# A change to a kernel

A Trainium2 kernel in raw Bass. Each change is traced through the code before it is run; then its result is given, and at the end why.

## The inputs

The reference program's inputs, by name, type and shape:

~~~text
x: float32 [6250, 256]
src: int32 [100000]
dst: int32 [100000]
edge_attr_64: float32 [100000, 64]
edge_type_16: int32 [100000]
edge_weight1: float32 [100000, 1]
L0_gnn_weight: float32 [16, 256, 256]
L0_gnn_gate_weight: float32 [16, 256, 1]
L1_gnn_W: float32 [256, 256]
L1_gnn_b: float32 [256]
L2_gnn_W1: float32 [320, 256]
L2_gnn_b1: float32 [256]
L2_gnn_W2: float32 [256, 256]
L2_gnn_b2: float32 [256]
L2_gnn_Wg: float32 [320, 256]
L2_gnn_bg: float32 [256]
L2_gnn_gamma: float32 [256]
L2_gnn_beta: float32 [256]
L3_gnn_W0: float32 [256, 256]
L3_gnn_b0: float32 [256]
L3_gnn_g0: float32 [256]
L3_gnn_beta0: float32 [256]
L3_gnn_W1: float32 [256, 256]
L3_gnn_b1: float32 [256]
L3_gnn_g1: float32 [256]
L3_gnn_beta1: float32 [256]
~~~

## The kernel

This version passes the check below. Parts that the changes do not touch are left out, as marked.

~~~python
from contextlib import ExitStack
import concourse.bass as bass
from concourse import mybir
ALU = mybir.AluOpType
ACT = mybir.ActivationFunctionType
F32 = mybir.dt.float32
I32 = mybir.dt.int32
R32 = mybir.dt.float32r
P = 128
N, D = 6250, 256
E, DE, R = 100000, 64, 16
KC = D // P
NB = 50
FULL = N // P
TAIL = N - FULL * P
EPP = 125
EPT = E // EPP
USED = FULL + 1
TILES = 832
SLOTS = TILES * P
U = 8
BODY = 2 * U
CH = 4
RING = BODY // CH
TURNS = TILES // BODY
SC = 16
SCHUNKS = EPT // SC
RW = 6
SW = 3
MS = 4
SUM_LAG = 4
LOW_LAG = 4
LATE = 16
AW = D + 1
EPS = 1e-5
TB = 7
assert TILES * P >= E + USED * (P - 1) and TILES % BODY == 0 and EPT % (2 * SC) == 0
class Chain:
    def __init__(self, eng, sem):
        self.eng, self.sem, self.base, self.n = eng, sem, 0, 0
    def step(self, ins):
        ins.then_inc(self.sem, 1)
        self.n += 1
    def wait(self):
        self.eng.wait_ge(self.sem, self.base + self.n)
    def enter(self, i, per):
        self.outer, self.per = self.base + self.n, per
        self.base, self.n = self.outer + i * per, 0
    def leave(self, turns):
        assert self.n == self.per, (self.n, self.per)
        self.base, self.n = self.outer + turns * self.per, 0
def program(nc, x, src, dst, edge_attr, edge_type, edge_weight, w_rel, w_gate, w_l1, b_l1,
            w1, b1, w2, b2, wg, bg, gamma, beta, w_a, b_a, g_a, be_a, w_b, b_b, g_b, be_b, out):
    ctx = ExitStack()
    with ctx:
        def sb(name, shape, dt=F32):
            return ctx.enter_context(nc.sbuf_tensor(name, shape, dt))
        def sem(name):
            return ctx.enter_context(nc.semaphore(name))
        t_rel = nc.dram_tensor("t_rel", (NB * P * R, D), F32).ap()
        t_h = nc.dram_tensor("t_h", (NB * P, D), F32).ap()
        t_pg = nc.dram_tensor("t_pg", (NB * P, 2 * D), F32).ap()
        t_x3 = nc.dram_tensor("t_x3", (NB * P, D), F32).ap()
        t_y1 = nc.dram_tensor("t_y1", (NB * P, D), F32).ap()
        r_dst = nc.dram_tensor("r_dst", (SLOTS, RW), I32).ap()
        r_src = nc.dram_tensor("r_src", (SLOTS, SW), I32).ap()
        d_tb = nc.dram_tensor("d_tb", (3, TB * P), I32).ap()
        d_tf = nc.dram_tensor("d_tf", (1, TB * P), F32).ap()
        X = sb("X", [P, NB, D])
        acc = sb("acc", [P, NB, AW])
        accf = acc[:, :, :].rearrange("p b w -> p (b w)")
        wrel = accf[:, 0:KC * R * D].rearrange("p (c n) -> p c n", c=KC)
# ... lines 73 to 78 left out
        G = arena[:, :].rearrange("p (s n) -> p s n", s=U)
# ... lines 80 to 82 left out
        scat = sb("scat", [EPP, 2, SC * RW], I32)
# ... lines 84 to 95 left out
        blks = sb("blks", [P, 8, 64])
        blki = sb("blki", [P, 64], I32)
        tbf = sb("tbf", [P, 4, TB])
        tbi = sb("tbi", [P, 3, TB], I32)
# ... lines 100 to 105 left out
        wgate = sb("wgate", [P, KC, R])
# ... lines 107 to 124 left out
        st = sb("st", [P, 2, 2 * D])
# ... lines 126 to 133 left out
        ts, sg = (early[:, k * 2 * D:(k + 1) * 2 * D].rearrange("p (s n) -> p s n", s=2) for k in range(2))
        attrT = sb("attrT", [P, 2, P], R32)
        HTh, HTl = sb("HTh", [P, 2, KC, P], R32), sb("HTl", [P, 2, KC, P], R32)
        gs, msg = xs, st[:, :, :].rearrange("p s n -> p (s n)").rearrange("p (s n) -> p s n", s=MS)
        mh, ml = sb("mh", [P, MS, D], R32), sb("ml", [P, MS, D], R32)
        ps = [ctx.enter_context(nc.psum_tensor(f"ps{i}", [P, 512], F32)) for i in range(8)]
        s_ld = {k: sem("ld_" + k) for k in ("edges", "x", "wrel", "wgate", "parts", "late")}
        xpad = sem("xpad")
        consts = sem("consts")
        tmpl_ready, prefilled = sem("tmpl_ready"), sem("prefilled")
        v_sem, a_sem = sem("v_chain"), sem("a_chain")
        raw_used = sem("raw_used")
        counted, based = sem("counted"), sem("based")
        slots_ready = [sem(f"slots_ready{k}") for k in range(2)]
        scratch_free = sem("scratch_free")
        v_branch = sem("v_branch")
        listed = sem("listed")
        tb_ready, tb_stored, tb_back = sem("tb_ready"), sem("tb_stored"), sem("tb_back")
        scat_in = [[sem(f"scat_in{k}{i}") for i in range(2)] for k in range(2)]
        scattered = [[sem(f"scattered{k}{i}") for i in range(2)] for k in range(2)]
        went_on = sem("went_on")
# ... lines 155 to 173 left out
        HALF = {0: 0, 1: 1, 2: 0, 3: 1, 4: 1}
        VIEW = [r_dst.rearrange("(p t) w -> p (t w)", p=P), r_src.rearrange("(p t) w -> p (t w)", p=P)]
        WORDS = [RW, SW]
        PER = [16 * CH if HALF[L] == 0 else 16 for L in range(5)]
        BEFORE = [TURNS * sum(PER[:L]) for L in range(5)]
        def X_(b):
            return X[:, bass.ds(b, 1), :].rearrange("p a w -> p (a w)")
        def acc_(b, w=D):
            return acc[:, bass.ds(b, 1), 0:w].rearrange("p a w -> p (a w)")
        @block.sync
        def _(sp):
            def load(name, dst_ap, src_ap):
                sp.dma_start(dst_ap, src_ap).then_inc(s_ld[name], 16)
            for L in range(5):
                sp.sem_inc(done[L], BODY)
# ... lines 189 to 210 left out
            for view, t, w in ((VIEW[0], tmpl, RW), (VIEW[1], tmpls, SW)):
                for k in range(4):
                    n_rep = TILES // U // 4
                    sp.dma_start(view[:, k * n_rep * U * w:(k + 1) * n_rep * U * w].rearrange("p (a w) -> p a w", a=n_rep),
                                 t[:, :].unsqueeze(1).broadcast_to([P, n_rep, U * w])).then_inc(prefilled, 16)
            for h in range(2):
                for k, w in enumerate((w1, wg)):
                    load("parts", st[h * DE:(h + 1) * DE, 0, k * D:(k + 1) * D], w[D:D + DE, :])
            load("parts", st[:, 1, :].rearrange("p (c o) -> p c o", c=KC), w2.rearrange("(c p) o -> p c o", p=P))
            sp.wait_ge(b2_clear, 1)
            for r in (0, 32):
                load("parts", b2w[r:r + 1, :], b2.rearrange("(a d) -> a d", a=1))
            load("late", wl1[:, :, :], w_l1.rearrange("(c p) o -> p c o", p=P))
            load("late", bpg[:, 0:D], b1.partition_broadcast(P))
            load("late", bpg[:, D:2 * D], bg.partition_broadcast(P))
            def scatter_chunks(k):
                sp.wait_ge(slots_ready[k], 1)
                rw = WORDS[k]
                big = (recd, recs[0:EPP])[k].rearrange("p t w -> p (t w)")
                for par in range(2):
                    if k == 0:
                        sp.wait_ge(scattered[1][par], 16 * SC * (SCHUNKS // 2))
                    sp.dma_start(scat[:, par, 0:SC * rw], big[:, par * SC * rw:(par + 1) * SC * rw])\
                      .then_inc(scat_in[k][par], 16)
                with sp.Fori(1, SCHUNKS // 2) as c:
                    for par in range(2):
                        sp.wait_ge(scattered[k][par], c * (16 * SC))
                        sp.dma_start(scat[:, par, 0:SC * rw], big[:, bass.ds((c * 2 + par) * (SC * rw), SC * rw)])\
                          .then_inc(scat_in[k][par], 16)
                for par in range(2):
                    sp.wait_ge(scattered[k][par], 16 * SC * (SCHUNKS // 2))
            def tile_tables():
                sp.wait_ge(tb_ready, 1)
                for k in range(3):
                    sp.dma_start(d_tb[k, :].rearrange("(p j) -> p j", p=P), tbi[:, k, :]).then_inc(tb_stored, 16)
                sp.dma_start(d_tf[0, :].rearrange("(p j) -> p j", p=P), tbf[:, 3, :]).then_inc(tb_stored, 16)
                sp.wait_ge(tb_stored, 64)
                for k in range(3):
                    sp.dma_start(tbrow[:, k, :], d_tb[k:k + 1, 0:TILES]).then_inc(tb_back, 16)
                sp.dma_start(node0[:, :], d_tf[0, 0:TILES].partition_broadcast(P)).then_inc(tb_back, 16)
            first_regs = [sp.alloc_register(f"first{j}") for j in range(BODY)]
            def record_chunks(L, features=False):
                k = HALF[L]
                w = CH * WORDS[k]
                with sp.Fori(0, TURNS) as c:
                    if k == 0:
                        sp.load(first_regs, tbrow[0:1, 2, bass.ds(c * BODY, BODY)])
                    for q_ in range(RING):
                        sp.wait_ge(done[L], c * BODY + (q_ + 1) * CH)
                        if k == 1:
                            sp.dma_start(rec[:, q_ * w:(q_ + 1) * w], VIEW[k][:, bass.ds((c * RING + q_) * w, w)])\
                              .then_inc(rec_in[q_], 16)
                            continue
                        tiles = range(q_ * CH, (q_ + 1) * CH)
                        firsts = [sp.snap(first_regs[j], min_val=0, max_val=SLOTS - P) for j in tiles]
                        for j, first_ in zip(tiles, firsts):
                            sp.dma_start(rec[:, j * RW:(j + 1) * RW], r_dst[bass.ds(first_, P), :])\
                              .then_inc(rec_in[q_], 16)
                        if features:
                            for j, first_ in zip(tiles, firsts):
                                sp.dma_start(attr[:, j, :], edge_attr[bass.ds(first_, P), :])\
                                  .then_inc(attr_in[q_], 16)
            def store_blocks(L, table, buf, ready, credits):
                with sp.Fori(0, NB // 2) as c:
                    for par in range(2):
                        sp.wait_ge(ready, c * 2 + par + (1 + credits))
                        sp.dma_start(table[bass.ds((c * 2 + par) * P, P), :], buf[par])\
                          .then_inc(n[L][f"sto{par}"], 16)
            tile_tables()
            sp.wait_ge(tb_back, 64)
            in_order = sp.value_load(flagi[0:1, 0:1], min_val=0, max_val=1)
            sp.wait_ge(prefilled, 16 * 8)
            with sp.If(in_order == 1):
                sp.dma_start(r_dst[0:E, :].rearrange("(p t) w -> p (t w)", p=EPP), recd.rearrange("p t w -> p (t w)"))\
                  .then_inc(listed, 16)
                sp.wait_ge(listed, 16)
            scatter_chunks(1)
            with sp.If(in_order == 0):
                scatter_chunks(0)
            for name, a in (("b_l1", b_l1), ("gamma", gamma), ("beta", beta), ("b_a", b_a), ("g_a", g_a),
                            ("be_a", be_a), ("b_b", b_b), ("g_b", g_b), ("be_b", be_b)):
                load("late", rows[name][:, :], a.partition_broadcast(P))
            for a, b in ((wab[:, 0], w_a), (wab[:, 1], w_b), (wpg[:, :, 0:D], w1[0:D, :]), (wpg[:, :, D:2 * D], wg[0:D, :])):
                load("late", a, b.rearrange("(c p) o -> p c o", p=P))
            record_chunks(0)
            store_blocks(0, t_h, [st[:, par, 0:D] for par in range(2)], n[0]["st"], 2)
            record_chunks(1)
            store_blocks(1, t_pg, [st[:, par, :] for par in range(2)], n[1]["st"], 2)
            with sp.If(in_order == 1):
                record_chunks(2, features=True)
            with sp.Else():
                record_chunks(2)
            store_blocks(2, t_x3, [xs[:, par, :] for par in range(2)], n[2]["xs"], 0)
            record_chunks(3)
            store_blocks(3, t_y1, [st[:, par, 0:D] for par in range(2)], n[3]["ys"], 2)
            record_chunks(4)
            sp.wait_ge(n[4]["mm"], NB + 2)
            with sp.Fori(0, NB // 2) as c:
                for par in range(2):
                    sp.wait_ge(x3_used, c * 2 + par + 1)
                    sp.dma_start(xs[:, par, :], t_x3[bass.ds((c * 2 + par) * P, P), :]).then_inc(x3_in[par], 16)
            with sp.Fori(0, FULL // 2) as c:
                for par in range(2):
                    sp.wait_ge(out_ready, c * 2 + par + 1)
                    sp.dma_start(out[bass.ds((c * 2 + par) * P, P), :], st[:, par, 0:D]).then_inc(n[4][f"sto{par}"], 16)
            sp.wait_ge(out_ready, FULL + 1)
            sp.dma_start(out[FULL * P:N, :], st[0:TAIL, 0, 0:D]).then_inc(n[4]["sto0"], 16)
            sp.wait_ge(n[4]["sto0"], 16 * (FULL // 2 + 1) + 16)
            sp.wait_ge(n[4]["sto1"], 16 * (FULL // 2) + 16)
        @block.gpsimd
        def _(pool):
# ... lines 322 to 329 left out
            pool.iota(tcol[:, :], [[1, TB]], base=0, channel_multiplier=TB,
                      allow_small_or_imprecise_dtypes=True).then_inc(consts, 1)
            pool.iota(recd[:, :, 4], [[1, EPT]], base=0, channel_multiplier=EPT).then_inc(consts, 1)
            pool.memset(recd[:, :, RW - 1], 0).then_inc(consts, 1)
            pool.memset(tmpl[:, :], 0).then_inc(consts, 1)
# ... lines 335 to 338 left out
            pool.affine_select(out=ident[:, :], in_=ident[:, :], compare_op=ALU.not_equal, fill=1.0,
                               base=0, pattern=[[-1, P]], channel_multiplier=1).then_inc(consts, 1)
            pool.affine_select(out=tri[:, :], in_=ones[:, :], compare_op=ALU.is_gt, fill=0.0,
                               base=0, pattern=[[1, P]], channel_multiplier=-1).then_inc(consts, 1)
            pool.memset(tmpl[:, :].bitcast(F32).rearrange("p (t w) -> p t w", w=RW)[:, :, 2], -1.0).then_inc(tmpl_ready, 1)
            pool.memset(tmpls[:, :].bitcast(F32).rearrange("p (t w) -> p t w", w=SW)[:, :, 1], -1.0).then_inc(tmpl_ready, 1)
            def message_low(c, jj):
                T, m = c * BODY + jj, jj % MS
                pool.wait_ge(e["mh"], T + 1)
                pool.wait_ge(done[2], T + 1 + BODY - MS)
                nc.gpsimd.tensor_tensor(ml[:, m, :], msg[:, m, :], mh[:, m, :].bitcast(F32), ALU.subtract)\
                    .then_inc(e["ml"], 1)
            def scatter(k):
                rw = WORDS[k]
                with pool.Fori(0, SCHUNKS // 2) as c:
                    for par in range(2):
                        pool.wait_ge(scat_in[k][par], c * 16 + 16)
                        pool.sem_inc(went_on, 1)
                        for j in range(SC):
                            r = scat[:, par, j * rw:(j + 1) * rw]
                            pool.indirect_dma_start(out=(r_dst, r_src)[k], in_=r, in_offset=None,
                                                    out_offset=bass.IndirectOffsetOnAxis(ap=r[:, rw - 1:rw], axis=0))\
                                .then_inc(scattered[k][par], 16)
            def gather(L, table, column, width, features=False):
                rw = WORDS[HALF[L]]
                def turn(c, first=False):
                    for j in range(BODY):
                        q_, s, r = j // CH, j % U, rec[:, j * rw:(j + 1) * rw]
                        if j % CH == 0:
                            pool.wait_ge(rec_in[q_], c * PER[L] + (BEFORE[L] + PER[L]))
                            pool.sem_inc(went_on, 1)
                            for t in range(j, j + CH) if features else ():
                                pool.indirect_dma_start(
                                    out=attr[:, t, :], out_offset=None, in_=edge_attr,
                                    in_offset=bass.IndirectOffsetOnAxis(ap=rec[:, t * RW + 4:t * RW + 5], axis=0))\
                                    .then_inc(attr_in[q_], 16)
                        if L == 2:
                            pool.wait_ge(e["gs"], c * BODY + j + 1)
                        else:
                            pool.wait_ge(done[L], c * BODY + j + 1 + U)
                        pool.sem_inc(went_on, 1)
                        pool.indirect_dma_start(out=G[:, s, 0:width], out_offset=None, in_=table,
                                                in_offset=bass.IndirectOffsetOnAxis(ap=r[:, column:column + 1], axis=0))\
                            .then_inc(gathered[s], 16)
                        if L == 2 and not (first and j < LOW_LAG):
                            message_low(c, j - LOW_LAG)
                if L == 2:
                    turn(0, first=True)
                with pool.Fori(int(L == 2), TURNS) as c:
                    turn(c)
                for j in range(BODY - LOW_LAG, BODY if L == 2 else 0):
                    message_low(TURNS - 1, j)
            def clear(L):
                pool.wait_ge(n[L - 1]["accok"], 1)
                pool.memset(accf, 0.0).then_inc(acc_clear, 1)
            pool.wait_ge(prefilled, 16 * 8)
            pool.wait_ge(tb_ready, 1)
            in_order = pool.value_load(flagi[0:1, 0:1], min_val=0, max_val=1)
            scatter(1)
            with pool.If(in_order == 0):
                scatter(0)
            pool.wait_ge(scratch_free, 1)
            pool.wait_ge(q["ev"], NB * R + 8)
            pool.memset(accf, 0.0).then_inc(acc_clear, 1)
            def stored(L):
                for par in range(2):
                    pool.wait_ge(n[L][f"sto{par}"], 16 * (NB // 2) + 16)
            for par in range(2):
                pool.wait_ge(q[f"st{par}"], 16 * NB + 16)
            gather(0, t_rel, 0, D)
            clear(1)
            pool.memset(G[:, :, D:D + 1], 1.0).then_inc(ones_in, 1)
            stored(0)
            gather(1, t_h, 0, D)
            clear(2)
            stored(1)
            with pool.If(in_order == 1):
                gather(2, t_pg, 1, 2 * D)
            with pool.Else():
                gather(2, t_pg, 1, 2 * D, features=True)
            clear(3)
# ... lines 420 to 425 left out
        def _(dve):
            ch = Chain(dve, v_sem)
            V = nc.vector
            dve.wait_ge(s_ld["edges"], 16 * 7)
            dve.wait_ge(consts, 14)
            ri = [raw[:, k, :].bitcast(I32) for k in range(5)]
# ... lines 432 to 444 left out
            ch.wait()
            for key, r in ((1, ri[1]), (0, ri[0])):
                ch.step(V.tensor_scalar(sc, r, 7, None, ALU.arith_shift_right))
                ch.wait()
                ch.step(V.tensor_copy(blk["dst" if key else "src"], sc))
                ch.wait()
            V.memset(tj[:, :], 0.0).then_inc(raw_used, 1)
            for k, key in enumerate(("dst", "src")):
                with dve.Fori(0, USED) as d:
                    ch.enter(d, 1)
                    ch.wait()
                    ch.step(V.tensor_scalar(ind, blk[key], lane[0:EPP, bass.ds(d, 1)], None, ALU.is_equal, ALU.add,
                                            accum_out=cnt[0:EPP, k, bass.ds(d, 1)]))
                    ch.leave(USED)
                ch.wait()
                dve.sem_inc(counted, 1)
            dve.wait_ge(based, 1)
            total, before, nt, end, first, base, shift = (blks[:, i, :] for i in range(7))
            for k in range(2):
                ch.step(V.tensor_copy(total[:, 0:USED + 1], ps[7][:, (2 * k + 1) * P:(2 * k + 1) * P + USED + 1]))
                ch.step(V.tensor_copy(before[:, 0:USED], ps[7][:, 2 * k * P:2 * k * P + USED]))
                ch.wait()
                u = slice(0, USED)
                ch.step(V.tensor_scalar(blki[:, u], total[:, u], float(P - 1), None, ALU.add))
                ch.wait()
                ch.step(V.tensor_scalar(blki[:, u], blki[:, u], 7, None, ALU.arith_shift_right))
                ch.wait()
                ch.step(V.tensor_copy(nt[:, u], blki[:, u]))
                ch.wait()
                ch.step(V.tensor_tensor_scan(end[:, u], ones[:, u], nt[:, u], 0.0, ALU.mult, ALU.add))
                ch.wait()
                ch.step(V.tensor_tensor(first[:, u], end[:, u], nt[:, u], ALU.subtract))
# ... lines 477 to 487 left out
                if k == 0:
# ... lines 489 to 493 left out
                    ch.step(V.tensor_copy(flagi[:, :], flag[:, 0:1]))
                    ch.step(V.tensor_scalar(tbf[:, 3, :], tbf[:, 0, :], float(P), None, ALU.mult))
                    ch.wait()
                    for j in range(TB):
                        ch.step(V.tensor_scalar(tj[:, m], end[:, m], tcol[:, j:j + 1], None, ALU.is_le))
                        ch.wait()
                        ch.step(V.tensor_tensor(tj[:, m], tj[:, m], base[:, m], ALU.mult))
                        ch.wait()
                        ch.step(V.tensor_reduce(tbf[:, 2, j:j + 1], tj[:, m], mybir.AxisListType.X, ALU.add))
                        ch.wait()
                    ch.step(V.scalar_tensor_tensor(out=tbf[:, 2, :], in0=tcol[:, :], scalar=float(P), in1=tbf[:, 2, :],
                                                   op0=ALU.mult, op1=ALU.add))
            ch.wait()
            ch.step(V.tensor_copy(tbi[:, :, :], tbf[:, 0:3, :]))
            ch.wait()
            dve.sem_inc(tb_ready, 1)
            def find_slots(k, key, ch):
                with dve.Fori(0, USED) as d:
                    ch.enter(d, 3)
                    ch.wait()
                    ch.step(V.tensor_scalar(ind, blk[key], lane[0:EPP, bass.ds(d, 1)], None, ALU.is_equal))
                    ch.wait()
                    ch.step(V.tensor_tensor_scan(run, ind, zero[0:EPP, 0:1].to_broadcast([EPP, EPT]),
                                                 blks[0:EPP, 6 + k, bass.ds(d, 1)], ALU.add, ALU.add))
                    ch.wait()
                    dve.sem_inc(went_on, 1)
                    ch.step(V.copy_predicated(slot, ind.bitcast(I32), run))
                    ch.leave(USED)
                ch.wait()
                if k == 0:
                    ch.step(V.tensor_copy(recd[:, :, RW - 1], slot))
                else:
                    si, hi = ind.bitcast(I32), run.bitcast(I32)
                    ch.step(V.tensor_copy(si, slot))
                    ch.wait()
                    ch.step(V.tensor_scalar(hi, si, 7, None, ALU.arith_shift_right))
                    ch.step(V.tensor_scalar(slot.bitcast(I32), si, P - 1, None, ALU.bitwise_and))
                    ch.wait()
                    ch.step(V.scalar_tensor_tensor(out=recs[0:EPP, :, SW - 1], in0=slot.bitcast(I32), scalar=float(TILES),
                                                   in1=hi, op0=ALU.mult, op1=ALU.add))
                ch.wait()
                dve.sem_inc(slots_ready[k], 1)
            find_slots(1, "src", ch)
            in_order = dve.value_load(flagi[0:1, 0:1], min_val=0, max_val=1)
            with dve.If(in_order == 0):
                find_slots(0, "dst", Chain(dve, v_branch))
            dve.sem_inc(scratch_free, 1)
            dve.wait_ge(s_ld["parts"], 16 * 7)
            def part(raw_ap, high, low):
                ch.step(V.tensor_copy(high, raw_ap))
                ch.wait()
                ch.step(V.tensor_tensor(low, raw_ap, high.bitcast(F32), ALU.subtract))
            part(st[:, 0, :], weh[:, :], wel[:, :])
            part(st[:, 1, :].rearrange("p (c o) -> p c o", c=KC), w2h[:, :, :], w2l[:, :, :])
            ch.wait()
            b2t = st[0:64, 0, 0:D]
# ... lines 550 to 558 left out
            def load_blocks(k, c):
                dve.load(blk_regs, tbrow[0:1, k, bass.ds(c * BODY, BODY)])
# ... lines 561 to 579 left out
            def add_tile(L, T, j, width, bank):
                b = dve.snap(blk_regs[j], min_val=0, max_val=USED - 1)
                dve.wait_ge(summed[L], T + 1)
                dve.wait_ge(done[L], T + BODY)
                a = acc_(b, width)
                V.tensor_tensor(a, a, bank[:, 0:width], ALU.add).then_inc(done[L], 1)
            def edge_adds(L, width):
                dve.wait_ge(acc_clear, L + 1)
                dve.wait_ge(tb_back, 64)
                LAG = 3
                with dve.Fori(0, TURNS) as c:
                    load_blocks(HALF[L], c)
                    for j in range(BODY + LAG):
                        if j < BODY:
                            make_hot(L, c * BODY + j, j, c)
                        if j >= LAG:
                            add_tile(L, c * BODY + j - LAG, j - LAG, width, ps[(j - LAG) % 4])
            def attr_low(c, jj):
                T, o = c * BODY + jj, jj % 2
                dve.wait_ge(e["atc"], T + 1)
                V.tensor_tensor(attrT[DE:P, o, :], ps[0][0:DE, 0:P], attrT[0:DE, o, :].bitcast(F32), ALU.subtract)\
                    .then_inc(e["atl"], 1)
            def hidden_low(c, jj):
                T, o = c * BODY + jj, jj % 2
                dve.wait_ge(e["relu"], T + 1)
                V.scalar_tensor_tensor(out=HTl[:, o, :, :].rearrange("p c n -> p (c n)"), in0=ps[1 + o][:, 0:D],
                                       scalar=0.0, in1=HTh[:, o, :, :].rearrange("p c n -> p (c n)").bitcast(F32),
                                       op0=ALU.max, op1=ALU.subtract).then_inc(e["htl"], 1)
            def gate_sum(c, jj):
                T, o = c * BODY + jj, jj % 2
                dve.wait_ge(e["gp"], T + 3)
                dve.wait_ge(e["sig"], T + 1)
                V.tensor_tensor(gs[:, o, :], ps[3 + o][:, 0:D], G[:, jj % U, D:2 * D], ALU.add).then_inc(e["gs"], 1)
            def message(c, jj):
                T, o = c * BODY + jj, jj % 2
                dve.wait_ge(e["sig"], T + 3)
                dve.wait_ge(e["core"], T + 3)
                dve.wait_ge(e["ml"], T + 1)
                V.tensor_tensor(msg[:, jj % MS, :], ps[5 + o][:, 0:D], sg[:, o, :], ALU.mult).then_inc(e["msg"], 1)
            def edge2_turn(c, first=False, last=False):
                if first:
                    load_blocks(0, c)
# ... lines 622 to 633 left out
            def edge2():
                dve.wait_ge(acc_clear, 3)
                attr_low(0, 0)
                edge2_turn(0, first=True)
                with dve.Fori(1, TURNS - 1) as c:
                    edge2_turn(c)
                edge2_turn(TURNS - 1, last=True)
                message(TURNS - 1, BODY - 1)
                for j in range(BODY - SUM_LAG, BODY):
                    add_tile(2, (TURNS - 1) * BODY + j, j, D, ps[7])
# ... lines 644 to 661 left out
            def stat(b, of):
                V_out = stats[:, bass.ds(b, 1), :].rearrange("p a w -> p (a w)")
                ch.step(V.bn_stats(V_out, of))
            def normed(dst_ap, of, b):
                return V.tensor_scalar(dst_ap, of, mean[:, bass.ds(b, 1)], rstd[:, bass.ds(b, 1)],
                                       ALU.subtract, ALU.mult)
            def residual(L, relu):
                with dve.Fori(0, NB) as b:
                    ch.enter(b, 2)
                    if relu:
                        ch.step(V.scalar_tensor_tensor(out=X_(b), in0=acc_(b), scalar=0.0, in1=X_(b),
                                                       op0=ALU.max, op1=ALU.add))
                    else:
                        ch.step(V.tensor_tensor(X_(b), acc_(b), X_(b), ALU.add))
                    ch.wait()
                    stat(b, X_(b))
                    ch.leave(NB)
                ch.wait()
            def normalise_and_bias(L, width, bias):
                S = n[L]
                with dve.Fori(0, NB // 2) as c:
                    for par in range(2):
                        T = c * 2 + par
# ... lines 685 to 687 left out
                    for par in range(2):
                        T = c * 2 + par
                        dve.wait_ge(S["mm"], T + 3)
                        dve.wait_ge(S[f"sto{par}"], c * 16 + 16)
                        V.tensor_tensor(st[:, par, 0:width], ps[par][:, 0:width], bias, ALU.add).then_inc(S["st"], 1)
            edge_adds(0, D)
            dve.wait_ge(done[0], TILES + BODY)
            dve.wait_ge(s_ld["x"], 32)
            dve.wait_ge(s_ld["late"], 16 * LATE)
            residual(0, True)
            finish_stats(0, 0)
# ... lines 699 to 733 left out
            with dve.Fori(0, NB // 2) as c:
                for par in range(2):
                    T = c * 2 + par
                    dve.wait_ge(n[2]["xsc"], T + 1)
                    dve.wait_ge(n[2][f"sto{par}"], c * 16 + 16)
                    normed(xs[:, par, :], acc_(T), T).then_inc(n[2]["xs"], 1)
            dve.wait_ge(n[2]["xs"], NB)
            dve.sem_inc(n[2]["accok"], 1)
            for L, bias, g, be in ((3, "b_a", "g_a", "be_a"), (4, "b_b", "g_b", "be_b")):
                S = n[L]
# ... lines 744 to 746 left out
                with dve.Fori(0, NB // 2) as c:
                    ch.enter(c, 2)
                    for par in range(2):
                        T = c * 2 + par
# ... lines 751 to 753 left out
                    for par in range(2):
                        T = c * 2 + par
                        dve.wait_ge(S["mm"], T + 3)
                        V.tensor_tensor(acc_(T), ps[par][:, 0:D], rows[bias][:, :], ALU.add).then_inc(S["st"], 1)
                        dve.wait_ge(S["st"], T + 3)
                        stat(T, acc_(T))
                    ch.leave(NB // 2)
                finish_stats(L, 0)
                with dve.Fori(0, NB // 2) as c:
                    ch.enter(c, 4 if L == 3 else 8)
                    for par in range(2):
                        T = c * 2 + par
# ... lines 766 to 772 left out
                    for par in range(2):
                        T = c * 2 + par
                        dve.wait_ge(S["sg"], T + 1)
                        if L == 3:
                            dve.wait_ge(S["xsc"], T + 1)
                            dve.wait_ge(S[f"sto{par}"], c * 16 + 16)
                            V.tensor_tensor(st[:, par, 0:D], ts[:, par, :], sg[:, par, :], ALU.mult).then_inc(S["ys"], 1)
                        else:
                            V.tensor_tensor(X_(T), ts[:, par, :], sg[:, par, :], ALU.mult).then_inc(S["ys"], 1)
# ... lines 782 to 793 left out
            with dve.Fori(0, NB // 2) as c:
                for par in range(2):
                    T = c * 2 + par
                    dve.wait_ge(n[4][f"sto{par}"], c * 16 + 16)
                    normed(st[:, par, 0:D], X_(T), T).then_inc(out_ready, 1)
        @block.scalar
        def _(act):
            A = nc.scalar
            def warm_sigmoid():
                A.activation(warm[:, :], zero[:, :], ACT.Sigmoid).then_inc(went_on, 1)
            def into_X(sem_, value, T, of):
                act.wait_ge(sem_, value)
                act.sem_inc(went_on, 1)
                return A.activation(X_(T), of, ACT.Copy)
            act.wait_ge(s_ld["x"], 32)
            act.wait_ge(raw_used, 1)
            warm_sigmoid()
            trows = t_rel.rearrange("(m r) d -> m (r d)", r=R)
            with act.Fori(0, NB // 2) as c:
                for par in range(2):
                    T = c * 2 + par
# ... lines 815 to 823 left out
                    for g in range(R // 2):
                        h = g // 4
                        act.wait_ge(q["pr"], T * (R // 2) + (g + 1))
                        if g % 4 == 0:
                            act.wait_ge(q[f"st{h}"], T * 16 + 16)
                        for r in range(2):
                            A.activation(stage[:, h, ((g % 4) * 2 + r) * D:((g % 4) * 2 + r + 1) * D],
                                         ps[g % 4][:, r * D:(r + 1) * D], ACT.Copy,
                                         scale=gate[:, par, 2 * g + r:2 * g + r + 1]).then_inc(q["ev"], 1)
                        if g % 4 == 3:
                            act.wait_ge(q["ev"], T * R + (8 * (h + 1) + 8))
                            act.dma_start(trows[bass.ds(T * P, P), h * 8 * D:(h + 1) * 8 * D], stage[:, h, :])\
                               .then_inc(q[f"st{h}"], 16)
            def std(L, which):
                act.wait_ge(n[L]["var"], which + 1)
                A.activation(lt[:, 1, :], lt[:, 0, :], ACT.Sqrt, bias=epsc[:, 0:1]).then_inc(n[L]["std"], 1)
            def transposed(L, T, par):
                S = n[L]
                act.wait_ge(S["tp"], T + 3)
                act.wait_ge(S["mm"], T + 1)
                A.activation(xT[:, par, :, :], ps[6 + par][:, 0:D].rearrange("p (c n) -> p c n", c=KC), ACT.Copy)\
                    .then_inc(S["tpc"], 1)
            def node_plain(L):
                std(L, 0)
                with act.Fori(0, NB // 2) as c:
                    for par in range(2):
                        T = c * 2 + par
                        into_X(n[L]["xs"], T + 1, T, xs[:, par, :]).then_inc(n[L]["xsc"], 1)
                        transposed(L, T, par)
            node_plain(0)
            node_plain(1)
            def attr_high(T, jj):
                act.wait_ge(e["at"], T + 1)
                act.wait_ge(e["gp"], T + 1)
                A.activation(attrT[0:DE, jj % 2, :], ps[0][0:DE, 0:P], ACT.Copy).then_inc(e["atc"], 1)
            def message_high(T, jj):
                act.wait_ge(e["msg"], T + 3)
                act.wait_ge(done[2], T + 1 + BODY - MS)
                A.activation(mh[:, jj % MS, :], msg[:, jj % MS, :], ACT.Copy).then_inc(e["mh"], 1)
            def gate_of(T, jj):
                act.wait_ge(e["gs"], T + 1 + U)
                act.wait_ge(e["msg"], T + 1)
                A.activation(sg[:, jj % 2, :], gs[:, jj % 2, :], ACT.Sigmoid).then_inc(e["sig"], 1)
            def act_step(T, j, first=False, last=False):
                if not last:
                    attr_high(T + 1, j + 1)
                act.wait_ge(e["ht"], T + 1)
                act.wait_ge(e["core"], T + 1)
                A.activation(HTh[:, j % 2, :, :], ps[1 + j % 2][:, 0:D].rearrange("p (c n) -> p c n", c=KC), ACT.Relu)\
                    .then_inc(e["relu"], 1)
                if not first or j >= 1:
                    gate_of(T - 1, j - 1)
                if not first or j >= 2:
                    message_high(T - 2, j - 2)
# ... lines 878 to 891 left out
            with act.Fori(0, NB // 2) as c:
                for par in range(2):
                    T = c * 2 + par
                    into_X(n[2]["xs"], T + 1, T, xs[:, par, :]).then_inc(n[2]["xsc"], 1)
            for L in (3, 4):
                S = n[L]
# ... lines 898 to 901 left out
                with act.Fori(0, NB // 2) as c:
                    for par in range(2):
                        T = c * 2 + par
# ... lines 905 to 907 left out
                    if L == 3:
                        for par in range(2):
                            T = c * 2 + par
                            into_X(S["ys"], T + 3, T, st[:, par, 0:D]).then_inc(S["xsc"], 1)
            std(4, 1)
        @block.tensor
        def _(pe):
            T_ = nc.tensor
            pe.wait_ge(consts, 14)
            pe.wait_ge(counted, 2)
            for k in range(2):
                for h, m in enumerate((tri, ones)):
                    last = T_.matmul(ps[7][:, (2 * k + h) * P:(2 * k + h) * P + USED + 1], m[0:EPP, :],
                                     cnt[0:EPP, k, 0:USED + 1], start=True, stop=True)
            last.then_inc(based, 1)
            pe.wait_ge(s_ld["wgate"], 16)
            pe.wait_ge(s_ld["wrel"], 32)
            with pe.Fori(0, NB // 2) as c:
                for par in range(2):
                    T = c * 2 + par
                    pe.wait_ge(q["xs"], T + 1)
                    pe.wait_ge(q["xtc"], T + 1)
                    for k in range(KC):
                        last = T_.transpose(ps[4 + par][:, k * P:(k + 1) * P], xs[:, par, k * P:(k + 1) * P], ident[:, :])
                    last.then_inc(q["xt"], 1)
                    pe.wait_ge(q["xtc"], T + 3)
                    pe.wait_ge(q["gate"], T + 1)
                    for k in range(KC):
                        last = T_.matmul(ps[6][:, 0:R], xT[:, par, k, :], wgate[:, k, :], start=k == 0, stop=k == KC - 1)
                    last.then_inc(q["pg"], 1)
                    for g in range(R // 2):
                        pe.wait_ge(q["ev"], T * R + (2 * g + 2))
                        for k in range(KC):
                            last = T_.matmul(ps[g % 4][:, :], xT[:, par, k, :], wrel[:, k, g * 2 * D:(g + 1) * 2 * D],
                                             start=k == 0, stop=k == KC - 1)
                        last.then_inc(q["pr"], 1)
            def rows_in(L, c, jj):
                pe.wait_ge(gathered[jj % U], (c * 2 + (jj // U + 1 + 2 * TURNS * L)) * 16)
            def edge_sums(L, width):
                with pe.Fori(0, TURNS) as c:
                    for j in range(BODY):
                        pe.wait_ge(hot[L], c * BODY + j + 1)
                        rows_in(L, c, j)
                        pe.wait_ge(done[L], c * BODY + j + (1 + BODY - 4))
                        rows_of = weighted[:, j % U, :] if L == 0 else onehot[:, j % U, :].bitcast(F32)
                        T_.matmul(ps[j % 4][:, 0:width], rows_of, G[:, j % U, 0:width],
                                  start=True, stop=True).then_inc(summed[L], 1)
            def transposes(L, T, par):
                S = n[L]
                pe.wait_ge(S["xs"], T + 1)
                pe.wait_ge(S["tpc"], T + 1)
                for k in range(KC):
                    last = T_.transpose(ps[6 + par][:, k * P:(k + 1) * P], xs[:, par, k * P:(k + 1) * P], ident[:, :])
                last.then_inc(S["tp"], 1)
            def products(L, weights, width):
                S = n[L]
                with pe.Fori(0, NB // 2) as c:
                    for par in range(2):
                        transposes(L, c * 2 + par, par)
                    for par in range(2):
                        T = c * 2 + par
                        pe.wait_ge(S["tpc"], T + 3)
                        pe.wait_ge(S["st"], T + 1)
                        for k in range(KC):
                            last = T_.matmul(ps[par][:, 0:width], xT[:, par, k, :], weights[:, k, :],
                                             start=k == 0, stop=k == KC - 1)
                        last.then_inc(S["mm"], 1)
            edge_sums(0, D)
            pe.wait_ge(s_ld["late"], 16 * LATE)
            products(0, wl1, D)
            pe.wait_ge(ones_in, 1)
            edge_sums(1, AW)
            products(1, wpg, 2 * D)
            def A(c, jj):
                pe.wait_ge(attr_in[jj // CH % RING], (c + (jj // BODY + 1)) * (16 * CH))
                pe.wait_ge(e["atl"], c * BODY + (jj + 1))
                pe.sem_inc(went_on, 1)
                T_.transpose(ps[0][0:DE, 0:P], attr[:, jj % BODY, :], ident[:, :]).then_inc(e["at"], 1)
            def B(c, jj):
# ... lines 987 to 990 left out
                for k in range(KC):
# ... lines 992 to 994 left out
                    last = T_.matmul(o, wel[:, k * P:(k + 1) * P], attrT[:, jj % 2, :], start=False, stop=True)
                last.then_inc(e["ht"], 1)
                pe.wait_ge(e["gs"], T + U - 1)
                o = ps[3 + jj % 2][:, 0:D]
                T_.matmul(o, attrT[:, jj % 2, :], weh[:, D:2 * D], start=True, stop=False)
                T_.matmul(o, attrT[:, jj % 2, :], wel[:, D:2 * D], start=False, stop=True).then_inc(e["gp"], 1)
            def C(c, jj):
                T = c * BODY + jj
                pe.wait_ge(e["htl"], T + 3)
                pe.wait_ge(e["msg"], T + 1)
                o = ps[5 + jj % 2][:, 0:D]
                for k in range(KC):
                    for n_, (a, b) in enumerate(((HTh, w2h), (HTh, w2l), (HTl, w2h))):
                        T_.matmul(o, a[:, jj % 2, k, :], b[:, k, :], start=k == 0 and n_ == 0, stop=False)
                T_.matmul(o, ones_r[:, :], b2h[:, :], start=False, stop=True).then_inc(e["core"], 1)
            def D_(c, jj):
                T = c * BODY + jj
                pe.wait_ge(hot[2], T + 1)
                pe.wait_ge(e["ml"], T + 1 + MS)
                pe.wait_ge(done[2], T + BODY)
                T_.matmul(ps[7][:, 0:D], onehot[:, jj % U, :], mh[:, jj % MS, :], start=True, stop=False)
                T_.matmul(ps[7][:, 0:D], onehot[:, jj % U, :], ml[:, jj % MS, :], start=False, stop=True)\
                    .then_inc(summed[2], 1)
            def pe_turn(c, first=False, last=False):
                for j in range(BODY):
                    if not (last and j == BODY - 1):
                        A(c, j + 1)
                    B(c, j)
                    if not first or j >= 1:
                        C(c, j - 1)
                    if not first or j >= SUM_LAG:
                        D_(c, j - SUM_LAG)
# ... lines 1027 to 1037 left out
_OUT = ((N, D), "float32")
def kernel(x, src, dst, edge_attr_64, edge_type_16, edge_weight1, L0_gnn_weight, L0_gnn_gate_weight,
# ... lines 1040 to 1058 left out
    for name, a in given:
        a = np.ascontiguousarray(a)
        arrays[f"in_{name}"] = a
        args[name] = nc.dram_tensor(f"in_{name}", a.shape, mybir.dt.from_np(a.dtype), kind="ExternalInput").ap()
    args["out"] = nc.dram_tensor("out_0", _OUT[0], mybir.dt.from_np(np.dtype(_OUT[1])), kind="ExternalOutput").ap()
# ... lines 1064 to 1067 left out
~~~

## The check

Each version is built for the chip and then run in the instruction-level simulator with its race detector on. The run must end, and the outputs must be finite and agree with the reference within bounds. A version can fail by a data race, a semaphore race, a deadlock, NaN or inf, wrong values, a read of memory that it has not written, or a refusal by the build. The simulator fills memory that was never written with NaN and refuses most reads of bytes that still belong to an earlier tile.

## Change 1, to the kernel above

~~~diff
--- before.py
+++ after.py
@@ -25,12 +25,14 @@
 TURNS = TILES // BODY
 SC = 16
 SCHUNKS = EPT // SC
+MORE_BLOCKS = 9
+SPLIT = (0, 4, 14, 18, SCHUNKS // 2)
 RW = 6
 SW = 3
 MS = 4
 SUM_LAG = 4
 LOW_LAG = 4
-LATE = 16
+LATE = 12
 AW = D + 1
 EPS = 1e-5
 TB = 7
@@ -137,7 +139,7 @@
         gs, msg = xs, st[:, :, :].rearrange("p s n -> p (s n)").rearrange("p (s n) -> p s n", s=MS)
         mh, ml = sb("mh", [P, MS, D], R32), sb("ml", [P, MS, D], R32)
         ps = [ctx.enter_context(nc.psum_tensor(f"ps{i}", [P, 512], F32)) for i in range(8)]
-        s_ld = {k: sem("ld_" + k) for k in ("edges", "x", "wrel", "wgate", "parts", "late")}
+        s_ld = {k: sem("ld_" + k) for k in ("edges", "x", "wrel", "wgate", "parts", "late", "last")}
         xpad = sem("xpad")
         consts = sem("consts")
         tmpl_ready, prefilled = sem("tmpl_ready"), sem("prefilled")
@@ -223,22 +225,24 @@
             load("late", wl1[:, :, :], w_l1.rearrange("(c p) o -> p c o", p=P))
             load("late", bpg[:, 0:D], b1.partition_broadcast(P))
             load("late", bpg[:, D:2 * D], bg.partition_broadcast(P))
-            def scatter_chunks(k):
-                sp.wait_ge(slots_ready[k], 1)
+            def scatter_chunks(k, a, b):
                 rw = WORDS[k]
                 big = (recd, recs[0:EPP])[k].rearrange("p t w -> p (t w)")
-                for par in range(2):
-                    if k == 0:
-                        sp.wait_ge(scattered[1][par], 16 * SC * (SCHUNKS // 2))
-                    sp.dma_start(scat[:, par, 0:SC * rw], big[:, par * SC * rw:(par + 1) * SC * rw])\
-                      .then_inc(scat_in[k][par], 16)
-                with sp.Fori(1, SCHUNKS // 2) as c:
+                if a == 0:
+                    sp.wait_ge(slots_ready[k], 1)
+                    for par in range(2):
+                        if k == 0:
+                            sp.wait_ge(scattered[1][par], 16 * SC * SPLIT[2])
+                        sp.dma_start(scat[:, par, 0:SC * rw], big[:, par * SC * rw:(par + 1) * SC * rw])\
+                          .then_inc(scat_in[k][par], 16)
+                with sp.Fori(max(a, 1), b) as c:
                     for par in range(2):
                         sp.wait_ge(scattered[k][par], c * (16 * SC))
                         sp.dma_start(scat[:, par, 0:SC * rw], big[:, bass.ds((c * 2 + par) * (SC * rw), SC * rw)])\
                           .then_inc(scat_in[k][par], 16)
                 for par in range(2):
-                    sp.wait_ge(scattered[k][par], 16 * SC * (SCHUNKS // 2))
+                    if b != SPLIT[1]:
+                        sp.wait_ge(scattered[k][par], 16 * SC * b)
             def tile_tables():
                 sp.wait_ge(tb_ready, 1)
                 for k in range(3):
@@ -276,24 +280,27 @@
                         sp.wait_ge(ready, c * 2 + par + (1 + credits))
                         sp.dma_start(table[bass.ds((c * 2 + par) * P, P), :], buf[par])\
                           .then_inc(n[L][f"sto{par}"], 16)
+            sp.wait_ge(prefilled, 16 * 8)
+            scatter_chunks(1, 0, SPLIT[1])
             tile_tables()
             sp.wait_ge(tb_back, 64)
             in_order = sp.value_load(flagi[0:1, 0:1], min_val=0, max_val=1)
-            sp.wait_ge(prefilled, 16 * 8)
             with sp.If(in_order == 1):
                 sp.dma_start(r_dst[0:E, :].rearrange("(p t) w -> p (t w)", p=EPP), recd.rearrange("p t w -> p (t w)"))\
                   .then_inc(listed, 16)
-                sp.wait_ge(listed, 16)
-            scatter_chunks(1)
+            with sp.Else():
+                sp.sem_inc(listed, 16)
+            scatter_chunks(1, SPLIT[1], SPLIT[2])
+            sp.wait_ge(listed, 16)
             with sp.If(in_order == 0):
-                scatter_chunks(0)
+                scatter_chunks(0, 0, SCHUNKS // 2)
             for name, a in (("b_l1", b_l1), ("gamma", gamma), ("beta", beta), ("b_a", b_a), ("g_a", g_a),
                             ("be_a", be_a), ("b_b", b_b), ("g_b", g_b), ("be_b", be_b)):
                 load("late", rows[name][:, :], a.partition_broadcast(P))
+            record_chunks(0)
+            scatter_chunks(1, SPLIT[2], SPLIT[4])
             for a, b in ((wab[:, 0], w_a), (wab[:, 1], w_b), (wpg[:, :, 0:D], w1[0:D, :]), (wpg[:, :, D:2 * D], wg[0:D, :])):
-                load("late", a, b.rearrange("(c p) o -> p c o", p=P))
-            record_chunks(0)
-            store_blocks(0, t_h, [st[:, par, 0:D] for par in range(2)], n[0]["st"], 2)
+                load("last", a, b.rearrange("(c p) o -> p c o", p=P))
             record_chunks(1)
             store_blocks(1, t_pg, [st[:, par, :] for par in range(2)], n[1]["st"], 2)
             with sp.If(in_order == 1):
@@ -348,9 +355,9 @@
                 pool.wait_ge(done[2], T + 1 + BODY - MS)
                 nc.gpsimd.tensor_tensor(ml[:, m, :], msg[:, m, :], mh[:, m, :].bitcast(F32), ALU.subtract)\
                     .then_inc(e["ml"], 1)
-            def scatter(k):
+            def scatter(k, a, b):
                 rw = WORDS[k]
-                with pool.Fori(0, SCHUNKS // 2) as c:
+                with pool.Fori(a, b) as c:
                     for par in range(2):
                         pool.wait_ge(scat_in[k][par], c * 16 + 16)
                         pool.sem_inc(went_on, 1)
@@ -392,11 +399,11 @@
                 pool.wait_ge(n[L - 1]["accok"], 1)
                 pool.memset(accf, 0.0).then_inc(acc_clear, 1)
             pool.wait_ge(prefilled, 16 * 8)
+            scatter(1, 0, SPLIT[2])
             pool.wait_ge(tb_ready, 1)
             in_order = pool.value_load(flagi[0:1, 0:1], min_val=0, max_val=1)
-            scatter(1)
             with pool.If(in_order == 0):
-                scatter(0)
+                scatter(0, 0, SCHUNKS // 2)
             pool.wait_ge(scratch_free, 1)
             pool.wait_ge(q["ev"], NB * R + 8)
             pool.memset(accf, 0.0).then_inc(acc_clear, 1)
@@ -406,8 +413,10 @@
             for par in range(2):
                 pool.wait_ge(q[f"st{par}"], 16 * NB + 16)
             gather(0, t_rel, 0, D)
+            scatter(1, SPLIT[2], SPLIT[3])
             clear(1)
             pool.memset(G[:, :, D:D + 1], 1.0).then_inc(ones_in, 1)
+            scatter(1, SPLIT[3], SPLIT[4])
             stored(0)
             gather(1, t_h, 0, D)
             clear(2)
@@ -449,7 +458,8 @@
                 ch.step(V.tensor_copy(blk["dst" if key else "src"], sc))
                 ch.wait()
             V.memset(tj[:, :], 0.0).then_inc(raw_used, 1)
-            for k, key in enumerate(("dst", "src")):
+            total, before, nt, end, first, base, shift = (blks[:, i, :] for i in range(7))
+            def count(k, key):
                 with dve.Fori(0, USED) as d:
                     ch.enter(d, 1)
                     ch.wait()
@@ -458,9 +468,7 @@
                     ch.leave(USED)
                 ch.wait()
                 dve.sem_inc(counted, 1)
-            dve.wait_ge(based, 1)
-            total, before, nt, end, first, base, shift = (blks[:, i, :] for i in range(7))
-            for k in range(2):
+                dve.wait_ge(based, 2 - k)
                 ch.step(V.tensor_copy(total[:, 0:USED + 1], ps[7][:, (2 * k + 1) * P:(2 * k + 1) * P + USED + 1]))
                 ch.step(V.tensor_copy(before[:, 0:USED], ps[7][:, 2 * k * P:2 * k * P + USED]))
                 ch.wait()
@@ -503,10 +511,6 @@
                         ch.wait()
                     ch.step(V.scalar_tensor_tensor(out=tbf[:, 2, :], in0=tcol[:, :], scalar=float(P), in1=tbf[:, 2, :],
                                                    op0=ALU.mult, op1=ALU.add))
-            ch.wait()
-            ch.step(V.tensor_copy(tbi[:, :, :], tbf[:, 0:3, :]))
-            ch.wait()
-            dve.sem_inc(tb_ready, 1)
             def find_slots(k, key, ch):
                 with dve.Fori(0, USED) as d:
                     ch.enter(d, 3)
@@ -533,7 +537,14 @@
                                                    in1=hi, op0=ALU.mult, op1=ALU.add))
                 ch.wait()
                 dve.sem_inc(slots_ready[k], 1)
+            count(1, "src")
+            ch.wait()
             find_slots(1, "src", ch)
+            count(0, "dst")
+            ch.wait()
+            ch.step(V.tensor_copy(tbi[:, :, :], tbf[:, 0:3, :]))
+            ch.wait()
+            dve.sem_inc(tb_ready, 1)
             in_order = dve.value_load(flagi[0:1, 0:1], min_val=0, max_val=1)
             with dve.If(in_order == 0):
                 find_slots(0, "dst", Chain(dve, v_branch))
@@ -850,6 +861,9 @@
                         T = c * 2 + par
                         into_X(n[L]["xs"], T + 1, T, xs[:, par, :]).then_inc(n[L]["xsc"], 1)
                         transposed(L, T, par)
+                    for par in range(2 if L == 0 else 0):
+                        act.wait_ge(n[L]["st"], c * 2 + par + 3)
+                        act.dma_start(t_h[bass.ds((c * 2 + par) * P, P), :], st[:, par, 0:D]).then_inc(n[L][f"sto{par}"], 16)
             node_plain(0)
             node_plain(1)
             def attr_high(T, jj):
@@ -914,15 +928,16 @@
         def _(pe):
             T_ = nc.tensor
             pe.wait_ge(consts, 14)
-            pe.wait_ge(counted, 2)
-            for k in range(2):
+            def bases(k):
+                pe.wait_ge(counted, 2 - k)
                 for h, m in enumerate((tri, ones)):
                     last = T_.matmul(ps[7][:, (2 * k + h) * P:(2 * k + h) * P + USED + 1], m[0:EPP, :],
                                      cnt[0:EPP, k, 0:USED + 1], start=True, stop=True)
-            last.then_inc(based, 1)
+                last.then_inc(based, 1)
+            bases(1)
             pe.wait_ge(s_ld["wgate"], 16)
             pe.wait_ge(s_ld["wrel"], 32)
-            with pe.Fori(0, NB // 2) as c:
+            def relations(c):
                 for par in range(2):
                     T = c * 2 + par
                     pe.wait_ge(q["xs"], T + 1)
@@ -941,6 +956,11 @@
                             last = T_.matmul(ps[g % 4][:, :], xT[:, par, k, :], wrel[:, k, g * 2 * D:(g + 1) * 2 * D],
                                              start=k == 0, stop=k == KC - 1)
                         last.then_inc(q["pr"], 1)
+            with pe.Fori(0, MORE_BLOCKS) as c:
+                relations(c)
+            bases(0)
+            with pe.Fori(MORE_BLOCKS, NB // 2) as c:
+                relations(c)
             def rows_in(L, c, jj):
                 pe.wait_ge(gathered[jj % U], (c * 2 + (jj // U + 1 + 2 * TURNS * L)) * 16)
             def edge_sums(L, width):
@@ -977,6 +997,7 @@
             products(0, wl1, D)
             pe.wait_ge(ones_in, 1)
             edge_sums(1, AW)
+            pe.wait_ge(s_ld["last"], 16 * 4)
             products(1, wpg, 2 * D)
             def A(c, jj):
                 pe.wait_ge(attr_in[jj // CH % RING], (c + (jj // BODY + 1)) * (16 * CH))
~~~

### Trace

**Step 1. Inventory, in diff order.**
- Constants: `MORE_BLOCKS = 9`, `SPLIT = (0, 4, 14, 18, 25)`, and `LATE` 16 to 12.
- New semaphore `s_ld["last"]`.
- `scatter_chunks(k, a, b)` takes a range: `scat`, `scat_in`, `scattered`, `slots_ready`.
- SP order: source chunks 0-3, tables, list DMA, source 4-13, wait `listed`, possibly dst 0-24, `rows`, `record_chunks(0)`, source 14-24, `wab`/`wpg`, `record_chunks(1)`. The layer 0 `store_blocks` goes.
- Pool: source 0-13 before `tb_ready`; 14-17 after `gather(0)`; 18-24 after `clear(1)` and the ones.
- DVE: `count(k, key)` per half, source first; `tbi`, `tb_ready` after `count(0)`.
- ACT: stores `t_h` from `st` in `node_plain(0)`.
- PE: `bases(1)`, 9 relation turns, `bases(0)`, 16 turns; a wait on `last`.

**Step 2. Load counts.** "late" holds `wl1` (1), `bpg` (2) and `rows` (9), so 12 loads and 192 = 16 * LATE. "last" holds 4 loads, and PE waits 64 before `products(1, wpg, ...)`, the first printed use of `wpg`. `wab` belongs to layers 3 and 4, later on PE. Nothing before that needs the four moved weights.

**Step 3. counted, based and bank 7.** DVE increments `counted` to 1 after the source loop. PE `bases(1)` waits 2-1 = 1 and writes `ps[7]` columns 256-306 and 384-434; `based` becomes 1, and DVE waits 2-1 = 1. For k=0 both waits are 2. Can `bases(0)` hit the bank while DVE reads it? The two source-half copies are followed by `ch.wait()` before later work, and the second `counted` comes after the dst loop, so they are complete. Relations use `ps[0..3]`, `ps[4+par]` and `ps[6]`, not bank 7. The new `start=True` clears bits and not data, and nothing accumulates there. `cnt[..., 0, d]` is written while PE may read `cnt[..., 1, :]`: disjoint bytes.

**Step 4. Reversed halves on DVE.** Does `find_slots(1)` destroy what `count(0)` needs? It writes `ind`, `run`, `slot` and `recs`; `count(0)` reads `blk["dst"]`, which the older order also kept until `find_slots(0)`. `find_slots(1)` reads `blks[..., 7, ...]`, the k=1 row, before k=0 rewrites the shared rows 0-5. The printed table `tbf[:, 2, :]` is made under `if k == 0` from `end` and `base` of that same call. The omitted block lines cannot be followed in detail. `tbi` is copied after both calls, with `ch.wait()` on each side. The chain's `enter(d, 1)` and `enter(d, 3)` start from the count reached, so the new sequence keeps its arithmetic.

**Step 5. Early cycle?** Pool sits in `scatter(1, 0, 14)`. SP supplies chunks 0-3, then waits `tb_ready`. DVE reaches it after `based` = 2. PE gives that after 9 relation turns, which wait on `xs`, `xtc`, `gate` and `ev`. `ev` is ACT's; the others' producers are in omitted lines, with no DVE producer printed. ACT waits `raw_used`, incremented before either count. Nothing printed in this path waits on Pool's chunks 4-13. So DVE sets `tb_ready`, SP goes on, and Pool is fed chunk 4.

**Step 6. Chunk arithmetic.** Source: chunk pair 0 is primed after `slots_ready[1]`; `Fori(1,4)` waits 256, 512, 768. The end wait is skipped for b=4, yet `Fori(4,14)` starts with 1024 = 4*256 before refilling `scat[:, par]`. It ends at 3584. The dst pass starts after 14*256 and ends at 25*256 on its own semaphore. Source c=14 waits 3584, already met, and `scat` is free since the dst pass was drained. The last trip, c=24, waits 6144; the end wait is 6400. Pool waits `c*16+16`: 240 at c=14, 400 at c=24, matching the absolute count.

**Step 7. The list DMA.** With in_order = 1, `listed` gets 16 from the DMA; otherwise from `sem_inc`. One branch runs, and `sp.wait_ge(listed, 16)` follows source pair 13. It precedes the `rows` loads and `record_chunks(0)`, the first reader of `r_dst`. `prefilled` 128 is waited earlier, so the write into `r_dst` stays ordered. `find_slots(0)` does not rewrite `recd` when in_order is 1.

**Step 8. Longer life of recs.** Its bytes are now read until chunk 24. What lies over them? The layout lines are omitted. `wab` and `wpg` are loaded only after the 6400 waits; if they share bytes with `recs`, that closes it. `rows` comes after the whole of `recd` is used. Whether `onehot`, `weighted` or another layer 0 buffer lies on `recs` cannot be seen and is not guessed. G shares `arena`; no printed line puts `recs` there.

**Step 9. rec reuse without store_blocks(0).** `record_chunks(1)` at c=0 waits `done[1] >= 4`, met by the initial 16. The removed loop used to hold SP until layer 0 had finished. What holds it now? SP must see scattered 6400; Pool issues 18-24 only after `clear(1)` waits `n[0]["accok"]`. That follows the layer 0 residual, itself behind `done[0] >= TILES + BODY`, 848. All layer 0 gathers and sums are then complete, so `rec` is free.

**Step 10. Middle cycle?** SP stalls around c=19 until Pool passes `accok`. DVE's layer 0 work needs `late` (already issued), PE products and ACT. Beyond the initial credits, its waits on `sto0` and `sto1` are met by ACT's stores, not SP's. PE needs `last` only after `edge_sums(1)`. Pool passes `clear(1)`, serves 18-24, then `stored(0)`. No cycle shows.

**Step 11. ACT stores.** For c=0 ACT copies both X blocks and both transposes, then waits `st >= 3` and 4: the two credits plus DVE blocks 0 and 1. DVE block 0 needs `mm` 3, which needs both `tpc`, already produced. At c=12 the waits are 27 and 28; at c=24, 51 and 52. DVE at c=1 needs `sto0 >= 32`, the credit plus ACT's first DMA. Pool's `stored(0)` waits 16*25+16 = 416, and 25 DMAs plus the credit give it. `gather(1, t_h)` is behind that full count, which the Trainium skill's DMA page names as the sign that all data has landed. Layer 1's writes of `st` depend on those gathers, so they cannot overtake layer 0's store reads. Could an ACT DMA meet the c=0 credit wait? It needs `st` 3, which comes after that DVE wait. A DMA from ACT is a legal HWDGE copy, SBUF to DRAM, with no cast.

**Step 12. r_src.** `gather(0)` uses `r_dst` records only. `record_chunks(1)` is the first reader of `r_src` and follows both 6400 waits on the same engine.

**Step 13. Weighing.** No printed line yields a fault. The riskiest new access is the early refill of `rec` by `record_chunks(1)`, closed by `pool.wait_ge(n[L - 1]["accok"], 1)` ahead of chunks 18-24 together with SP's final `scattered` wait. The remaining doubt is what overlaps `recs` and the omitted lines of `count`. The forecast is a pass.

Verdict before the run: it passes the check (chance of passing: 82 in 100).

### Result

The version passed the check.

## Why change 1 passed

A near version deadlocked:

~~~text
DeadlockException: Deadlock detected!
simulate(): machine quiescent with 8 timeline(s) still parked — deadlock:
  Core 0: DVE waits for SP, SP waits for PL, PL waits for DVE.
  The program has branches, so an instruction said to be still to come may never run.
  Core 0: DVE is stuck at I-3515 (RegisterMove): ld_late (Sem105) is 192 and must be >= 256. SP I-449 (DMACopy, kernel.py:188) would add 16, but comes 7 instructions after I-9968, where SP is stuck; 3 more instructions would add to it.
[cut]
~~~

From that version to this one:

~~~diff
--- before.py
+++ after.py
@@ -33,5 +33,5 @@
 SUM_LAG = 4
 LOW_LAG = 4
-LATE = 16
+LATE = 12
 AW = D + 1
 EPS = 1e-5
@@ -140,5 +140,5 @@
         mh, ml = sb("mh", [P, MS, D], R32), sb("ml", [P, MS, D], R32)
         ps = [ctx.enter_context(nc.psum_tensor(f"ps{i}", [P, 512], F32)) for i in range(8)]
-        s_ld = {k: sem("ld_" + k) for k in ("edges", "x", "wrel", "wgate", "parts", "late")}
+        s_ld = {k: sem("ld_" + k) for k in ("edges", "x", "wrel", "wgate", "parts", "late", "last")}
         xpad = sem("xpad")
         consts = sem("consts")
@@ -301,5 +301,5 @@
             scatter_chunks(1, SPLIT[2], SPLIT[4])
             for a, b in ((wab[:, 0], w_a), (wab[:, 1], w_b), (wpg[:, :, 0:D], w1[0:D, :]), (wpg[:, :, D:2 * D], wg[0:D, :])):
-                load("late", a, b.rearrange("(c p) o -> p c o", p=P))
+                load("last", a, b.rearrange("(c p) o -> p c o", p=P))
             record_chunks(1)
             store_blocks(1, t_pg, [st[:, par, :] for par in range(2)], n[1]["st"], 2)
@@ -998,4 +998,5 @@
             pe.wait_ge(ones_in, 1)
             edge_sums(1, AW)
+            pe.wait_ge(s_ld["last"], 16 * 4)
             products(1, wpg, 2 * D)
             def A(c, jj):
~~~

Chunk pairs 14 to 24 now sit in the middle of layer 0, and this could close a cycle. SP runs `scatter_chunks(1, SPLIT[2], SPLIT[4])` after `record_chunks(0)`. At c=19 it waits for 19*256 = 4864 on `scattered[1]`, which needs pair 18. Pool serves pair 18 only after `clear(1)`, which waits for `n[0]["accok"]` from DVE. Any SP load that DVE waits for before it sets `n[0]["accok"]` must therefore be issued before SP's wait at c=19.

`load("last", a, ...)` with `LATE = 12` keeps this right. DVE waits for 16*12 = 192 (1 + 2 + 9 loads, all issued before `record_chunks(0)`). The four later weights count on `s_ld["last"]`, which PE awaits at 64 before `products(1, wpg, 2 * D)`.

The near version left them on `late` with `LATE = 16`. Its message shows `ld_late` at 192 against 256, the four missing increments behind the point where SP is stuck, and the ring DVE, SP, Pool. The Pool wait is likely the one in `clear(1)`; the message does not name it. The rule, which comes from the code and the message, is that a counted wait must not include an increment queued behind work that depends on what the waiter does after that wait.

On a chip. No chip run of this version is shown, and a pass in the simulator leaves that open.

The trace in hindsight. The forecast was right. Step 10 decided it, with the load count of step 2: `late` is complete before SP stalls at c=19. The near run bears out that danger.

Step 11 says `mm` 3 "needs both `tpc`". The product of block 0 waits for `tpc` 3, which block 0's copy alone supplies above the two credits; the conclusion stands. Step 3's "256-306 and 384-434" holds only with the ends excluded: `USED + 1` is 50, so the columns are 256 to 305 and 384 to 433. Its clause that `cnt[..., 0, d]` is written "while PE may read" the other half is false: `count(1, "src")` ends its wait on `based` at 1 before `count(0, "dst")` starts, so the matmuls of `bases(1)` have already read `cnt`; the access is safe all the same.

Steps 4, 5, 8 and 9 rest partly on left-out lines: the `blks` rows, producers of `q`, what overlaps `recs`, and where `accok` is set. The pass settles those doubts for the simulator only, and only on the branches that this run took.

To carry over. When a queue's work is moved so that it waits on a later consumer, list every load queued behind it and check that no counted wait on the path to that consumer includes one of them. Where it does, split the semaphore's count if the waiter does not need that load yet, or issue the load before the moved work.
